# A change to a kernel

A Trainium2 kernel in Tile for eight cores. Each change is traced through the code before it is run; then its result is given, and at the end why.

## The inputs

From the reference program:

~~~python
kernel_name = 'mk_adj_resnorm_d4_adj_r2_c8e243'
~~~

The reference program's inputs, by name, type and shape, before any split over the cores:

~~~text
x: bfloat16 [4096, 64]
adj: bfloat16 [4096, 4096]
L0_gnn_W: bfloat16 [64, 64]
L0_gnn_b: bfloat16 [64]
L1_gnn_W: bfloat16 [64, 128]
L2_gnn_W: bfloat16 [64, 64]
L2_gnn_Theta: bfloat16 [64, 64]
L2_gnn_Wq: bfloat16 [64, 64]
L2_gnn_bq: bfloat16 [64]
L2_gnn_Wv: bfloat16 [64, 64]
L2_gnn_bv: bfloat16 [64]
L3_gnn_weight: bfloat16 [64, 64]
L3_gnn_bias: bfloat16 [64]
~~~

## The kernel

This version passes the check below. Parts that the changes do not touch are left out, as marked.

~~~python
import math
import concourse.bass as bass
from concourse import mybir
from concourse.masks import make_identity
F32 = mybir.dt.float32
BF = mybir.dt.bfloat16
Alu = mybir.AluOpType
Act = mybir.ActivationFunctionType
AX = mybir.AxisListType.X
GROUPS = [list(range(8))]
I16 = mybir.dt.int16
ENG = mybir.EngineType
STEP = 128.0
W_SCALE = 2.0**27
def input_shard_spec():
    return {}
def kernel(tc, ins, outs):
    nc = tc.nc
    out = outs[0]
    adj, x = ins["adj"], ins["x"]
    V, S, G, PE, SY = nc.vector, nc.scalar, nc.gpsimd, nc.tensor, nc.sync
    pid = SY.partition_id()
    row0 = pid * 512
    gpid = G.partition_id()
    import contextlib
    with contextlib.ExitStack() as st:
        pool = st.enter_context(tc.sbuf_pool(name="sb", bufs=1))
        sm = st.enter_context(tc.sbuf_pool(name="sm", bufs=1))
        pbig = st.enter_context(tc.psum_pool(name="pbig", bufs=2))
        ptr = st.enter_context(tc.psum_pool(name="ptr", bufs=2))
        pmm = st.enter_context(tc.psum_pool(name="pmm", bufs=1))
        psm = st.enter_context(tc.psum_pool(name="psm", bufs=1))
        st.enter_context(tc.manual_schedule(engines={ENG.PE, ENG.DVE, ENG.Activation, ENG.Pool}))
        def gather(dst, src, pattern="R p f -> S p R f"):
            with tc.collective(replica_groups=GROUPS, shared_outs=[dst], sems=1) as cc:
                (recv,) = cc.sems
                kw = {"rearrange": pattern} if " S" in pattern.split("->")[0] else {"repeat": pattern}
                inc = cc.remote_dma_broadcast_einops(dst, src, remote_sem=recv, **kw)
                cc.wait_inc(recv, inc, acquire=[dst])
        def gather2(dsts, srcs, patterns=("R p f -> S p R f",) * 2):
            with tc.collective(replica_groups=GROUPS, shared_outs=dsts, sems=2) as cc:
                incs = []
                for d, z, q, pattern in zip(dsts, srcs, cc.sems, patterns):
                    kw = {"rearrange": pattern} if " S" in pattern.split("->")[0] else {"repeat": pattern}
                    incs.append(cc.remote_dma_broadcast_einops(d, z, remote_sem=q, **kw))
                for d, q, inc in zip(dsts, cc.sems, incs):
                    cc.wait_inc(q, inc, acquire=[d])
        S.preload_act_table_set("natural_log_exp_and_others")
        A = [pool.tile([128, 4096], BF, name=f"A{t}") for t in range(4)]
        xall = pool.tile([128, 32, 64], BF, name="xall", tag="xg", bufs=1)
        xown = pool.tile([128, 4, 64], BF, name="xown")
        nc.scalar.dma_start(out=xall[:], in_=x[:, :].rearrange("(T p) f -> p T f", p=128))
        W0 = pool.tile([128, 64], BF, name="w_W0")
        for a in range(2):
            nc.scalar.dma_start(out=W0[64 * a : 64 * a + 64, :], in_=ins["L0_gnn_W"][:, :])
        def load_A(t):
            for h in range(2):
                SY.dma_start(
                    out=A[t][:, h * 2048 : (h + 1) * 2048],
                    in_=adj[bass.ds(row0 + t * 128, 128), h * 2048 : (h + 1) * 2048],
                )
        def load(name, shape, src):
            w = pool.tile(shape, BF, name="w_" + name)
            G.dma_start(out=w[:], in_=src)
            return w
        load_A(0)
        load_A(1)
        SY.dma_start(out=xown[:], in_=x[bass.ds(row0, 512), :].rearrange("(t p) f -> p t f", p=128))
        load_A(2)
        load_A(3)
        B = pool.tile([128, 32, 512], BF, name="B")
        def load_B(q):
            SY.dma_start(
                out=B[:, 4 * q : 4 * q + 4, :],
                in_=adj[q * 512 : (q + 1) * 512, bass.ds(row0, 512)].rearrange("(T p) c -> p T c", p=128),
            )
        for q in range(3):
            load_B(q)
        ident = pool.tile([128, 128], BF, name="ident")
        make_identity(nc, ident[:])
        identf = pool.tile([128, 128], F32, name="identf")
        make_identity(nc, identf[:])
        ones = pool.tile([128, 128], BF, name="ones")
        G.memset(ones[:], 1.0)
        part = pool.tile([128, 128], BF, name="part")
        G.memset(part[:], 1.0 / 8192)
        epsc = pool.tile([128, 1], F32, name="epsc")
        G.memset(epsc[:], 1e-5)
        WW = pool.tile([64, 128], F32, name="WW")
        cen = pool.tile([64, 64], BF, name="cen")
        V.tensor_scalar(cen[:], ident[0:64, 0:64], -1.0 / 64, None, op0=Alu.add)
        epsw = pool.tile([128, 1], F32, name="epsw")
        G.memset(epsw[:], 1e-5 / W_SCALE / W_SCALE)
        tri = pool.tile([128, 128], BF, name="tri")
        G.memset(tri[:], -STEP)
        G.affine_select(out=tri[:], in_=tri[:], pattern=[[-1, 128]], compare_op=Alu.is_gt, fill=0.0, base=0, channel_multiplier=1)
        V.scalar_tensor_tensor(out=tri[:], in0=ident[:], scalar=100 * STEP, in1=tri[:], op0=Alu.mult, op1=Alu.add)
        uwin = pool.tile([128, 64], BF, name="uwin")
        G.memset(uwin[:, 0:32], 1.0)
        G.memset(uwin[:, 32:64], 0.0)
        xaug = pool.tile([128, 32, 65], BF, name="xaug", tag="asb")
        G.memset(xaug[:, :, 64:65], 1.0)
        b0 = load("b0", [128, 64], ins["L0_gnn_b"][:].unsqueeze(0).to_broadcast([128, 64]))
        W1 = load("W1", [64, 128], ins["L1_gnn_W"][:, :])
# ... lines 105 to 109 left out
        Wq = pool.tile([65, 64], BF, name="w_Wq")
        G.dma_start(out=Wq[0:64, :], in_=ins["L2_gnn_Wq"][:, :])
        G.dma_start(out=Wq[64:65, :], in_=ins["L2_gnn_bq"][:].unsqueeze(0))
        res = pool.tile([65, 64], BF, name="res")
        G.dma_start(out=res[64:65, :], in_=ins["L3_gnn_bias"][:].unsqueeze(0))
        G8 = pool.tile([128, 4160], BF, name="G8")
        G.memset(G8[64:128, :], 0.0)
        QT = pool.tile([128, 512], BF, name="QT")
        G.memset(QT[64:128, :], 0.0)
        AT = pool.tile([128, 32, 512], BF, name="AT")
        HT = pool.tile([128, 32, 512], BF, name="HT")
        p0 = pmm.tile([128, 4, 65], F32, name="p0", tag="mm")
        def flip0(n):
            t, g = n // 4, n % 4
            wide = n % 2 == 0
            tp = (pbig if wide else ptr).tile([128, 8, 128], BF, name="tpw" if wide else "tp", tag="big" if wide else "tr")
            for k in range(8):
                T = g * 8 + k
                PE.transpose(tp[:, k, :], A[t][:, T * 128 : (T + 1) * 128], ident[:])
            dst = AT[:, g * 8 : g * 8 + 8, t * 128 : (t + 1) * 128]
            if n % 5 in (1, 3) and n < 15:
                S.activation(dst, tp[:], Act.Copy)
            else:
                V.tensor_copy(dst, tp[:])
        def agg0(n):
            t, g = n // 4, n % 4
            for T in range(8 * g, 8 * g + 8):
                PE.matmul(p0[:, t, :], lhsT=AT[:, T, t * 128 : (t + 1) * 128], rhs=xaug[:, T, :], start=(T == 0), stop=(T == 31))
        def xT_of(g):
            pt = ptr.tile([128, 8, 128], BF, name="pt", tag="tr")
            for k in range(8):
                T = 16 * g + 2 * k
                PE.transpose(pt[:, k, :], xall[:, T : T + 2, :].rearrange("p a f -> p (a f)"), ident[:])
            xT0 = HT[:, 2 * g : 2 * g + 2, :].rearrange("p a (k i) -> p (a k) i", i=128)
            V.tensor_copy(xT0, pt[:])
            return xT0
        def h0_of(g, xT0):
            ph = pbig.tile([128, 16, 64], F32, name="ph", tag="big")
            for a in range(2):
                for k in range(8):
                    PE.matmul(ph[:, a * 8 + k, :], lhsT=xT0[64 * a : 64 * a + 64, k, :], rhs=W0[64 * a : 64 * a + 64, :], start=True, stop=True)
            for a in range(2):
                dst = xaug[:, 16 * g + a : 16 * g + 16 : 2, 0:64]
                if a:
                    V.tensor_copy(dst, ph[:, a * 8 : a * 8 + 8, :])
                else:
                    S.activation(dst, ph[:, a * 8 : a * 8 + 8, :], Act.Copy)
        xTs = [xT_of(0), xT_of(1)]
        flip0(0)
        h0_of(0, xTs[0])
        flip0(1)
        h0_of(1, xTs[1])
        xb = pool.tile([128, 4, 64], F32, name="xb")
        V.tensor_tensor(out=xb[:], in0=xown[:], in1=b0[:].unsqueeze(1).to_broadcast([128, 4, 64]), op=Alu.add)
        def ln_start(y, k, ps=None):
            z = y[:, 2 * k : 2 * k + 2, :] if ps is None else ps
            sq = sm.tile([128, 2, 64], F32, name="ln_q", tag="ln_q", bufs=2)
            S.activation(sq[:], z, Act.Square)
            s_ = sm.tile([128, 2], F32, name="ln_s", tag="ln_s", bufs=2)
            V.tensor_reduce(out=s_[:], in_=z, axis=AX, op=Alu.add)
            v = sm.tile([128, 2], F32, name="ln_v", tag="ln_v", bufs=2)
            V.tensor_reduce(out=v[:], in_=sq[:], axis=AX, op=Alu.add)
            m2 = sm.tile([128, 2], F32, name="ln_m2", tag="ln_m2", bufs=2)
            V.scalar_tensor_tensor(out=m2[:], in0=s_[:], scalar=1.0 / 64, in1=s_[:], op0=Alu.mult, op1=Alu.mult)
            V.tensor_tensor(out=v[:], in0=v[:], in1=m2[:], op=Alu.subtract)
            return s_, v
        def ln_rstd(v, eps=None):
            S.activation(v[:], v[:], Act.Ln, bias=(eps or epsc)[:], scale=1.0 / 64)
            S.activation(v[:], v[:], Act.Exp, scale=-0.5)
        def ln_out(out, y, k, s_, v, ps=None):
            h = slice(2 * k, 2 * k + 2)
            c = sm.tile([128, 2, 64], F32, name="ln_c", tag="ln_c", bufs=2)
            V.scalar_tensor_tensor(out=c[:], in0=s_[:].unsqueeze(2).to_broadcast([128, 2, 64]), scalar=-1.0 / 64, in1=y[:, h, :] if ps is None else ps, op0=Alu.mult, op1=Alu.add)
            V.tensor_tensor(out=out[:, h, :], in0=c[:], in1=v[:].unsqueeze(2).to_broadcast([128, 2, 64]), op=Alu.mult)
        def ln_matmul(y, k, fill_y, w, n, after, qp=(pmm, "mm")):
            h = slice(2 * k, 2 * k + 2)
            fill_y(k)
            s_, v = ln_start(y, k)
            yield
            tT = psm.tile([64, 2, 128], F32, name="tT", tag="sm")
            for u in range(2):
                PE.transpose(tT[:, u, :], y[:, 2 * k + u, :], identf[:])
            yT = sm.tile([64, 256], BF, name="yT", tag="yT", bufs=2)
            S.activation(yT[:].rearrange("f (u i) -> f u i", u=2), tT[:], Act.Copy)
            ln_rstd(v)
            yield
            q = qp[0].tile([128, 2, n], F32, name="lnq", tag=qp[1])
            for u in range(2):
                PE.matmul(q[:, u, :], lhsT=yT[:, u * 128 : (u + 1) * 128], rhs=w, start=True, stop=True)
            after(k, q, v)
            yield s_, v
        def run(*steps):
            for z in steps:
                r = next(z)
            return r
        def bc(v):
            return v[:].unsqueeze(2).to_broadcast([128, 2, 64])
        y = sm.tile([128, 4, 64], F32, name="y", tag="y")
        rdeg = pool.tile([128, 4], F32, name="rdeg")
        x1a = sm.tile([128, 4, 64], F32, name="x1a", tag="xnd")
        w1c = pool.tile([64, 128], BF, name="w1c")
        wvc = pool.tile([64, 64], BF, name="wvc")
        w3c = pool.tile([64, 64], BF, name="w3c")
        def y_0(k):
            h = slice(2 * k, 2 * k + 2)
            V.tensor_tensor(out=y[:, h, :], in0=p0[:, h, 0:64], in1=xb[:, h, :], op=Alu.add)
            V.tensor_scalar(rdeg[:, h], p0[:, h, 64], 1.0, None, op0=Alu.max)
        def halves(name):
            xg = pool.tile([128, 2, 8, 128], BF, name=name, tag="xg", bufs=1)
            return xg
        def send(xg, k, xs):
            gather(xg[:, k, :, :], xs[:].rearrange("p u f -> p (u f)"))
        def load_B_after(qs, g):
            for q in qs:
                V.tensor_copy(B[0:1, 4 * q, 0:1], g)
                load_B(q)
        held = []
        def send_pair(xg, k, xs):
            held.append(xs[:].rearrange("p u f -> p (u f)"))
            if k == 1:
                gather2([xg[:, 0, :, :], xg[:, 1, :, :]], held[-2:])
        def rhs_of(xg):
            return lambda k, r, u: xg[:, k, r, 64 * u : 64 * u + 64]
        def spmm_tiles(name):
            return [pbig.tile([128, 2, 512], F32, name=f"{name}{b}", tag="big") for b in range(2)]
        def spmm(P, lhsT, rhs, k, b):
            for w in range(2):
                t = 2 * b + w
                for r in range(8):
                    for u in range(2):
                        T = 4 * r + 2 * k + u
                        PE.matmul(P[b][:, w, 0:64], lhsT=lhsT[:, T, t * 128 : (t + 1) * 128], rhs=rhs(k, r, u), start=(k == 0 and r + u == 0), stop=(k == 1 and r + u == 8))
        def ones_row():
            xT = pool.tile([65, 512], BF, name="xT", tag="rowb")
            G.memset(xT[64:65, :], 1.0)
            return xT
        def warm(n, d=None, w=512):
            if d is None:
                d = ptr.tile([128, 512], F32, name="warm", tag="tr")
            for _ in range(n):
                PE.matmul(d[:, 0:w], lhsT=ident[:], rhs=A[0][:, 0:w], start=True, stop=True)
        def own_T(xt, mid=None, xT=None):
            xT = xT or ones_row()
            p = psm.tile([64, 4, 128], BF, name="oT", tag="sm")
            for t in range(4):
                PE.transpose(p[:, t, :], xt[:, t, :], ident[:])
            if mid:
                mid()
            V.tensor_copy(xT[0:64, :].rearrange("f (t i) -> f t i", t=4), p[:])
            return xT
        xg1 = halves("xg1")
        def after_0(k, q, v):
            ys = sm.tile([128, 2, 64], BF, name="y1s", tag="ys", bufs=2)
            V.tensor_tensor(out=ys[:], in0=q[:, :, 64:128], in1=bc(v), op=Alu.mult)
            send(xg1, k, ys)
            load_B_after([(3,), (4, 5, 6, 7)][k], ys[0:1, 0, 0:1])
            V.tensor_tensor(out=x1a[:, 2 * k : 2 * k + 2, :], in0=q[:, :, 0:64], in1=bc(v), op=Alu.mult)
        def weight_products():
            tW = psm.tile([64, 5, 64], BF, name="tW", tag="sm")
            PE.transpose(tW[:, 0, :], W1[:, 0:64], ident[0:64, 0:64])
            PE.transpose(tW[:, 1, :], W1[:, 64:128], ident[0:64, 0:64])
            PE.transpose(tW[:, 2, :], W2[:], ident[0:64, 0:64])
            PE.transpose(tW[:, 3, :], W3[:], ident[0:64, 0:64])
            wT = pool.tile([64, 4, 64], BF, name="wT")
            V.tensor_copy(wT[:], tW[:, 0:4, :])
            return wT
        def weight_products2(wT):
            prod = psm.tile([64, 5, 64], F32, name="prod", tag="sm")
            PE.matmul(prod[:, 0, :], lhsT=wT[:, 2, :], rhs=Th[:], start=True, stop=True)
            PE.matmul(prod[:, 1:3, :], lhsT=cen[:], rhs=wT[:, 0:2, :], start=True, stop=True)
            PE.matmul(prod[:, 3, :], lhsT=cen[:], rhs=Wv[:], start=True, stop=True)
            PE.matmul(prod[:, 4, :], lhsT=wT[:, 3, :], rhs=cen[:], start=True, stop=True)
            S.activation(WW[:, 0:64], W2[:], Act.Copy)
            S.activation(w1c[:].rearrange("k (a f) -> k a f", a=2), prod[:, 1:3, :], Act.Copy)
            V.tensor_copy(WW[:, 64:128], prod[:, 0, :])
            V.tensor_copy(wvc[:], prod[:, 3, :])
            V.tensor_copy(wT[:, 3, :], prod[:, 4, :])
        def weight_products3(wT):
            prod = psm.tile([64, 64], F32, name="prod3", tag="sm")
            PE.matmul(prod[:], lhsT=cen[:], rhs=wT[:, 3, :], start=True, stop=True)
            V.tensor_copy(w3c[:], prod[:])
        c0 = [ln_matmul(y, k, y_0, w1c[:], 128, after_0, (psm, "sm")) for k in range(2)]
        x1 = pool.tile([128, 4, 64], F32, name="x1", tag="xa")
        for n in range(2, 16):
            flip0(n)
            if n >= 4:
                agg0(n - 4)
            if n == 8:
                wT = weight_products()
            if n == 9:
                weight_products2(wT)
            if n == 10:
                weight_products3(wT)
            if n == 11:
                run(c0[0])
            if n == 13:
                run(c0[0])
            if n == 15:
                s0, v0 = run(c0[0])
        for n in range(12, 16):
            agg0(n)
        run(c0[1], c0[1])
        s1, v1 = run(c0[1])
        V.reciprocal(rdeg[:], rdeg[:])
        ln_out(x1, y, 0, s0, v0)
        ln_out(x1, y, 1, s1, v1)
        yl = sm.tile([128, 4, 64], F32, name="y1", tag="y")
        def y_1(k):
            h = slice(2 * k, 2 * k + 2)
            V.tensor_tensor(out=yl[:, h, :], in0=P1[k][:, :, 0:64], in1=rdeg[:, h].unsqueeze(2).to_broadcast([128, 2, 64]), op=Alu.mult)
            V.tensor_tensor(out=yl[:, h, :], in0=yl[:, h, :], in1=x1a[:, h, :], op=Alu.add)
            V.scalar_tensor_tensor(out=yl[:, h, :], in0=yl[:, h, :], scalar=0.0, in1=x1[:, h, :], op0=Alu.max, op1=Alu.add)
        xgv = None
        def after_1(k, q, v):
            vs = sm.tile([128, 2, 64], BF, name="vs", tag="ys", bufs=2)
            tmp = sm.tile([128, 2, 64], F32, name="vt", tag="ln_c", bufs=2)
            V.tensor_tensor(out=tmp[:], in0=q[:], in1=bc(v), op=Alu.mult)
            V.tensor_tensor(out=vs[:], in0=tmp[:], in1=bvb[:].unsqueeze(1).to_broadcast([128, 2, 64]), op=Alu.add)
            send_pair(xgv, k, vs)
        P1 = spmm_tiles("p1")
        c1 = [ln_matmul(yl, k, y_1, wvc[:], 64, after_1) for k in range(2)]
        r1 = rhs_of(xg1)
        spmm(P1, AT, r1, 0, 0)
        spmm(P1, AT, r1, 0, 1)
        spmm(P1, AT, r1, 1, 0)
        run(c1[0])
        spmm(P1, AT, r1, 1, 1)
        xgv = halves("xgv")
        run(c1[0])
# ... lines 339 to 344 left out
        s1, v1 = run(c1[1])
        ATi = AT[:].bitcast(I16)
        car = pool.tile([128, 512], BF, name="car")
        G.memset(car[:], 0.0)
        warm(8)
        def w_mask(q):
            V.tensor_scalar(AT[:, 4 * q : 4 * q + 4, :], AT[:, 4 * q : 4 * q + 4, :], 0.0, None, op0=Alu.not_equal)
        cnt = {}
        def w_count(Ts):
            if Ts[0] == 0:
                cnt["p"] = ptr.tile([128, 4, 32], F32, name="pcn", tag="tr")
                PE.matmul(cnt["p"][:], lhsT=QT[64:65, 0:128], rhs=QT[64:65, 0:128], start=True, stop=False)
            for T in Ts:
                for t in range(4):
                    PE.matmul(cnt["p"][:, t, :], lhsT=AT[:, T, t * 128 : (t + 1) * 128], rhs=uwin[:, 32 - T : 64 - T], start=False, stop=(T == 31 and t == 3))
            if Ts[-1] == 31:
                cnt["n"] = sm.tile([128, 4, 32], BF, name="cn", tag="xnd")
                S.activation(cnt["n"][:], cnt["p"][:], Act.Copy, scale=-STEP)
        def w_carry():
            pcr = ptr.tile([32, 4, 128], BF, name="pcr", tag="tr")
            for t in range(4):
                PE.transpose(pcr[:, t, :], cnt["n"][:, t, :], ident[:])
            S.activation(car[0:32, :].rearrange("a (t i) -> a t i", t=4), pcr[:], Act.Copy)
        x2 = pool.tile([128, 4, 64], F32, name="x2", tag="x2")
        ln_out(x2, yl, 0, s0, v0)
        ln_out(x2, yl, 1, s1, v1)
        x2b = sm.tile([128, 4, 64], BF, name="x2b", tag="xs")
        S.activation(x2b[:], x2[:], Act.Copy)
        bm = pool.tile([65, 1], F32, name="bm")
        V.tensor_reduce(out=bm[64:65, :], in_=res[64:65, :], axis=AX, op=Alu.add)
        G.tensor_scalar(bm[64:65, :], bm[64:65, :], 1.0 / 64, None, op0=Alu.mult)
        w_mask(0)
# ... lines 377 to 379 left out
        def w_start(n, pool=ptr, tag="tr"):
            for T in range(w_done[0], min(w_done[0] + n, 32)):
                pk = pool.tile([128, 512], F32, name="pk", tag=tag)
                PE.matmul(pk[:], lhsT=tri[:], rhs=AT[:, T, :], start=True, stop=False)
                PE.matmul(pk[:], lhsT=ident[:, T : T + 1].to_broadcast([128, 128]), rhs=car[:], start=False, stop=True)
                w_open.append((T, pk))
            w_done[0] = min(w_done[0] + n, 32)
        def w_end(on_dve=False):
            while w_open:
                T, pk = w_open.pop(0)
                if on_dve and (on_dve > 1 or T % 2):
                    V.tensor_scalar(ATi[:, T, :], pk[:], 0.0, None, op0=Alu.max)
                else:
                    S.activation(ATi[:, T, :], pk[:], Act.Relu)
        def w_wide(pool=pbig, tag="big", on_dve=True):
            T = w_done[0]
            pk = pool.tile([128, 512], F32, name="pk2", tag=tag)
            PE.matmul(pk[:], lhsT=tri[:], rhs=AT[:, T, :], start=True, stop=False)
            PE.matmul(pk[:], lhsT=ident[:, T : T + 1].to_broadcast([128, 128]), rhs=car[:], start=False, stop=True)
            if on_dve:
                V.tensor_scalar(ATi[:, T, :], pk[:], 0.0, None, op0=Alu.max)
            else:
                S.activation(ATi[:, T, :], pk[:], Act.Relu)
            w_done[0] += 1
        def w_fill(n, on_dve=False):
            for _ in range(n):
                w_start(1)
                w_end(on_dve)
        Hp = [pool.tile([128, 4096], BF, name=f"Hp{t}") for t in range(4)]
# ... lines 409 to 412 left out
        def allmax(src, scale, local, fill=None):
            m = sm.tile([128, 1], F32, name="am", tag="am")
            V.tensor_reduce(out=m[:], in_=src, axis=AX, op=Alu.max, negate=True)
            dg = sm.tile([128, 128], BF, name="dg", tag="dg")
            V.tensor_scalar(dg[:], ident[:], m[:], None, op0=Alu.mult)
            p = psm.tile([128, 128], F32, name="amp", tag="sm")
# ... lines 419 to 422 left out
            r = sm.tile([128, 1], F32, name="amr", tag="amr")
            V.tensor_reduce(out=r[:], in_=p[:], axis=AX, op=Alu.min)
            return r
        def all_sum(name, m, r, s):
            w = sm.tile([128, 1], F32, name="ws", tag="ws")
            S.activation(w[:], m[:], Act.Exp, bias=r[:], scale=-1.0)
            p = psm.tile([128, 1], F32, name=name, tag="sm")
            PE.matmul(p[:], lhsT=w[:].to_broadcast([128, 128]), rhs=s[:], start=True, stop=True)
            return p
        Tn = pool.tile([128, 4, 65], BF, name="Tn")
        G.memset(Tn[:, :, 64:65], 1.0)
        cmT = pool.tile([128, 128], BF, name="cmT")
        G.memset(cmT[:], 0.0)
        xno = pool.tile([128, 2, 512], BF, name="xno")
        G.memset(xno[:], 0.0)
        x, xbf = x2, x2b
        for it in range(2):
# ... lines 440 to 442 left out
            sq = sm.tile([128, 4, 64], F32, name="sqx", tag="y")
            S.activation(sq[:], x[:], Act.Square)
            ss = sm.tile([128, 4], F32, name="ss", tag="ss")
# ... lines 446 to 448 left out
            nrm = pool.tile([128, 4], F32, name="nrm", tag="nrm")
# ... lines 450 to 452 left out
            rin = sm.tile([128, 4], F32, name="rin", tag="rin")
            V.tensor_scalar(rin[:], nrm[:], 1e-8, None, op0=Alu.max)
            V.reciprocal(rin[:], rin[:])
            xn = sm.tile([128, 2, 2, 64], BF, name="xn", tag="yT", bufs=2)
            for h in range(2):
                G.tensor_tensor(out=xn[:, :, h, :], in0=x[:, 2 * h : 2 * h + 2, :], in1=rin[:, 2 * h : 2 * h + 2].unsqueeze(2).to_broadcast([128, 2, 64]), op=Alu.mult)
            xnd = sm.tile([128, 4, 2, 64], BF, name="xnd", tag="xnd")
            for h in range(2):
                G.tensor_copy(xnd[:, 2 * h : 2 * h + 2, :, :], xn[:, :, h, :].unsqueeze(2).to_broadcast([128, 2, 2, 64]))
            efs = pool.tile([64, 512], BF, name="efs", tag="efs")
            gtg = G8[:, 0:4096].rearrange("p (k r c) -> p k r c", k=2, c=256)
            ges = [None] * 4
            pgs = [pbig.tile([128, 64], F32, name=f"pg{b}", tag="big") for b in range(2)]
            pgs += [ptr.tile([128, 64], F32, name=f"pg{b}", tag="tr") for b in (2, 3)]
            def edge_features(k, cb, only=None):
                for r in range(8) if only is None else (only,):
                    for u in range(2):
                        PE.matmul(pgs[cb][:], lhsT=B[:, 4 * r + 2 * k + u, cb * 128 : (cb + 1) * 128], rhs=xgv[:, k, r, 64 * u : 64 * u + 64], start=(k == 0 and r + u == 0), stop=(k == 1 and r + u == 8))
            def ef_copy(cb):
                ges[cb] = sm.tile([128, 64], BF, name="ge", tag="ge", bufs=2)
                V.tensor_copy(ges[cb][:], pgs[cb][:])
            def ef_T(cb):
                pe2 = psm.tile([64, 128], BF, name="pe2", tag="sm")
                PE.transpose(pe2[:], ges[cb][:], ident[:])
                V.tensor_copy(efs[:, cb * 128 : (cb + 1) * 128], pe2[:])
                if cb % 2:
                    gather(gtg[0:64, cb // 2, :, :], efs[:, (cb - 1) * 128 : (cb + 1) * 128])
            if it:
                w_fill(1)
                pq = psm.tile([64, 512], F32, name="pq", tag="sm")
                PE.matmul(pq[:], lhsT=Wq[:], rhs=xT[:], start=True, stop=True)
                S.activation(QT[0:64, :], pq[:], Act.Copy, scale=0.125)
            for r in range(8):
                for cb in range(2):
# ... lines 487 to 491 left out
            if it == 0:
                pq = psm.tile([64, 512], F32, name="pq", tag="sm")
                PE.matmul(pq[:], lhsT=Wq[:], rhs=xT[:], start=True, stop=True)
                S.activation(QT[0:64, :], pq[:], Act.Copy, scale=0.125)
            for r in range(8):
                if r == 3:
# ... lines 498 to 511 left out
            def columns_of_x():
                pxf = psm.tile([64, 4, 128], F32, name="pxf", tag="sm")
                for t in range(4):
                    PE.transpose(pxf[:, t, :], x[:, t, :], identf[:])
                S.activation(xTf.rearrange("f a (b i) -> f (a b) i", b=2), pxf[:], Act.Copy)
            pc = pmm.tile([128, 32], F32, name="pc", tag="mm")
            PE.matmul(pc[:], lhsT=QT[64:65, 0:128], rhs=QT[64:65, 0:32], start=True, stop=False)
            class Rows:
                pass
            def row_max(z, eng):
                z.nm = sm.tile([128, 1], F32, name="nm", tag="nm", bufs=2)[:]
                if z.n == 4:
                    V.tensor_reduce(out=z.nm, in_=z.nx[:], axis=AX, op=Alu.min)
                else:
                    eng.tensor_scalar(z.nm, z.nx[:, 0:1], z.nx[:, 1:2], z.nx[:, z.n - 1 : z.n], op0=Alu.min, op1=Alu.min)
            def row_f(z):
                S.activation(z.f[:, : z.n], z.nx[:, : z.n], Act.Exp, bias=z.nm, scale=-1.0)
            def chunks(product, cols, view, out_exp, hooks, groups):
                pbs = {}
                def issue(n):
                    t, c = n // 4, n % 4
                    pb = pbig.tile([128, 1024], F32, name="pb", tag="big")
                    product(pb, t, c)
                    pbs[n] = pb
                def below(eng, t, g, cs):
                    z = R[t]
                    if len(cs) == 4:
                        V.tensor_reduce(out=z.nx[:, 0:1], in_=z.mx[:], axis=AX, op=Alu.max, negate=True)
                    elif len(cs) == 2:
                        eng.tensor_scalar(z.nx[:, g : g + 1], z.mx[:, cs[0] : cs[0] + 1], z.mx[:, cs[1] : cs[1] + 1], -1.0, op0=Alu.max, op1=Alu.mult)
                    else:
                        eng.tensor_scalar(z.nx[:, g : g + 1], z.mx[:, cs[0] : cs[0] + 1], -1.0, None, op0=Alu.mult)
                def exponentials(t, g, cs):
                    z = R[t]
                    e = cols(Hp[t][:], *cs)
                    S.activation(out_exp(e), e, Act.Exp, bias=z.nx[:, g : g + 1], accum_out=z.es[:, g : g + 1])
# ... lines 548 to 551 left out
                R = []
                for n in range(16):
                    t, c = n // 4, n % 4
                    if c == 0:
# ... lines 556 to 558 left out
                        for k in ("mx", "nx", "es", "f", "fs"):
                            setattr(z, k, sm.tile([128, 4], F32, name=k, tag=k, bufs=2))
                        R.append(z)
                    z = R[t]
                    V.tensor_tensor_reduce(out=cols(Hp[t][:], c), in0=view(pbs[n][:]), in1=cols(A[t][:], c), op0=Alu.mult, op1=Alu.max, scale=1.0, scalar=-3.0e38, accum_out=z.mx[:, c : c + 1])
                    eng = G if n < 15 else V
                    for g, cs in enumerate(z.groups):
                        if cs[-1] == c:
                            if n == 15:
                                hooks(n, R, True)
                            below(eng, t, g, cs)
                            if n == 15 and z.n > 1:
                                row_max(z, eng)
                            exponentials(t, g, cs)
                            if n == 15 and z.n > 1:
                                row_f(z)
                    if n < 15:
                        hooks(n, R, True)
                        if c == 3 and z.n > 1:
                            row_max(z, eng)
                            row_f(z)
                    if n + 2 < 16:
                        issue(n + 2)
                    hooks(n, R, False)
                return R
            def row_sum(z):
                z.tot = sm.tile([128, 1], F32, name="tot", tag="tot", bufs=2)
                V.tensor_tensor_reduce(out=z.fs[:, : z.n], in0=z.f[:, : z.n], in1=z.es[:, : z.n], op0=Alu.mult, op1=Alu.add, scale=1.0, scalar=0.0, accum_out=z.tot[:])
            later = []
            asend = sm.tile([128, 32], F32, name="asend", tag="asend")
            own = sm.tile([128, 32], F32, name="own", tag="own")
            wn = sm.tile([128, 4], F32, name="wn", tag="wn")
            G.memset(own[:], 0.0)
            T0 = pool.tile([128, 4, 64], F32, name="T0", tag="T0")
            q2s = {}
            def structural(k):
                if k == 0:
                    q2s["p"] = psm.tile([128, 4, 128], F32, name="q2", tag="sm")
                q2 = q2s["p"]
                for t in (k,):
                    PE.matmul(q2[:, t, :], lhsT=xTf[:, t // 2, t % 2 * 128 : t % 2 * 128 + 128], rhs=WW[:], start=True, stop=True)
            def norms(step):
                xw = q2s.get("w")
                if step == 0:
                    xw = q2s["w"] = sm.tile([128, 4, 64], F32, name="xw", tag="y")
                    S.activation(xw[:], q2s["p"][:, :, 0:64], Act.Square)
                elif step == 1:
                    V.tensor_reduce(out=wn[:], in_=xw[:], axis=AX, op=Alu.add)
                    V.tensor_scalar(wn[:], wn[:], 1e-16, None, op0=Alu.max)
                else:
                    S.activation(wn[:], wn[:], Act.Ln)
                    S.activation(wn[:], wn[:], Act.Exp, scale=0.5)
            for t in range(4):
                later.append(lambda t=t: structural(t))
            for step in range(3):
                later.append(lambda step=step: norms(step))
                for _ in range(2 - step if it else int(step == 1)):
                    later.append(lambda: None)
            def column_sums(t, z, w):
                def part(q):
                    for T in range(8 * q, 8 * q + 8):
                        c = 2 * (T % 4 // 2) + T // 16
                        g = [n for n, cs in enumerate(z.groups) if c in cs][0]
                        PE.matmul(pc[:, T : T + 1], lhsT=Hp[t][:, T * 128 : (T + 1) * 128], rhs=w[:, g : g + 1], start=False, stop=(t == 3 and T == 31))
                for q in range(4):
                    later.append(lambda q=q: part(q))
            def weights(t, z):
                wb = sm.tile([128, 4], BF, name="wb", tag="wb", bufs=2)
                if t == 3:
                    row_sum(z)
                    V.reciprocal(z.tot[:], z.tot[:])
                    V.tensor_scalar(wb[:, : z.n], z.f[:, : z.n], z.tot[:], None, op0=Alu.mult)
                else:
                    G.tensor_tensor(out=z.fs[:, 0 : z.n], in0=z.f[:, 0 : z.n], in1=z.es[:, 0 : z.n], op=Alu.mult)
                    if z.n == 3:
                        G.tensor_tensor(out=z.fs[:, 0:1], in0=z.fs[:, 0:1], in1=z.fs[:, 2:3], op=Alu.add)
                    G.tensor_tensor(out=z.fs[:, 2:3], in0=z.fs[:, 0:1], in1=z.fs[:, 1:2], op=Alu.add)
                    def scale():
                        V.reciprocal(z.fs[:, 3:4], z.fs[:, 2:3])
                        G.tensor_scalar(wb[:, 0 : z.n], z.f[:, 0 : z.n], z.fs[:, 3:4], None, op0=Alu.mult)
                    later.append(scale)
                column_sums(t, z, wb)
            def att_cols(z, c, d=None):
                v = z.rearrange("p (r k c) -> p r k c", k=2, c=256)
                if d is None:
                    return v[:, 4 * (c % 2) : 4 * (c % 2) + 4, c // 2, :]
                return v[:, :, c // 2, :]
            def att_product(pb, t, c):
                if it == 0 or c + 4 * t > 8:
                    warm(1, pb, 192)
                for h in range(2):
                    r = 4 * (c % 2) + 2 * h
                    PE.matmul(pb[:, h * 512 : (h + 1) * 512], lhsT=QT[:, t * 128 : (t + 1) * 128], rhs=gtg[:, c // 2, r : r + 2, :], start=True, stop=True)
            xns = sm.tile([128, 256], BF, name="xns", tag="yT", bufs=2)
            def normalized_columns():
                pn = ptr.tile([128, 6, 128], BF, name="pn", tag="tr")
                for a in range(2):
                    PE.transpose(pn[:, a, :], xn[:, a, :, :].rearrange("p h f -> p (h f)"), ident[:])
                for t in range(4):
                    PE.transpose(pn[:, 2 + t, :], xnd[:, t, :, :].rearrange("p d f -> p (d f)"), ident[:])
                S.activation(xns[:].rearrange("p (a i) -> p a i", a=2), pn[:, 0:2, :], Act.Copy)
                for k in range(2):
                    S.activation(xno[64 * k : 64 * k + 64, k, :].rearrange("p (a i) -> p a i", a=4), pn[64 * k : 64 * k + 64, 2:6, :], Act.Copy)
            def att_hooks(n, R, early):
                if n == -1:
# ... lines 664 to 668 left out
                t, c = n // 4, n % 4
                for _ in range(1 if n < 9 else 2):
                    if later:
                        later.pop(0)()
                if c == 1 and t:
                    weights(t - 1, R[t - 1])
                if n in (5, 8, 11, 14):
                    warm(1 + n // 14)
            R = chunks(
# ... lines 678 to 687 left out
            spare = pbig.tile([128, 512], F32, name="warm", tag="big")
            if it:
# ... lines 690 to 692 left out
                warm(4, spare)
            else:
                for q in (5, 6, 7):
                    w_mask(q)
                w_count(range(20))
            xng = pool.tile([128, 8, 256], BF, name="xng", tag="xng")
            weights(3, R[3])
            for z in later:
                z()
            S.activation(T0[:], q2s["p"][:, :, 64:128], Act.Copy)
            V.tensor_tensor(out=asend[:], in0=pc[:], in1=own[:], op=Alu.add)
            ag = pool.tile([128, 8, 32], F32, name="ag", tag="ag")
            gather2([ag[:], xng[:]], [asend[:], xns[:]])
            if it:
                w_fill(2)
                warm(5, spare)
            else:
                w_count(range(20, 32))
                w_carry()
                warm(1, spare)
            imp = sm.tile([128, 32], F32, name="imp", tag="imp")
            V.tensor_reduce(out=imp[:], in_=ag[:].rearrange("p r c -> p c r"), axis=AX, op=Alu.add)
            eis = sm.tile([128, 1], F32, name="eis", tag="eis")
            cm = sm.tile([128, 32], F32, name="cm", tag="cm")
            mi = sm.tile([128, 1], F32, name="mi", tag="mi")
            def local(m):
                G.tensor_scalar(mi[:], m[:], 1.0 / 8192, None, op0=Alu.mult)
                S.activation(cm[:], imp[:], Act.Exp, bias=mi[:], scale=1.0 / 8192, accum_out=eis[:])
            nmx = allmax(imp[:], part, local)
            impT = ptr.tile([32, 128], F32, name="impT", tag="tr")
# ... lines 723 to 726 left out
            iT = sm.tile([32, 128], F32, name="iT", tag="iT")
            S.activation(iT[:], impT[:], Act.Exp, bias=nmx[0:32, :], scale=1.0 / 8192)
            ei = sm.tile([128, 32], F32, name="ei", tag="ei")
# ... lines 730 to 735 left out
            def mask_T(q):
                prs[q] = (psm if q == 2 else ptr).tile([128, 4, 128], F32, name="pr", tag="sm" if q == 2 else "tr")
                for i in range(4):
                    r, a = 2 * q + i // 2, i % 2
                    for h in range(2):
                        T = 4 * r + 2 * h + a
                        PE.matmul(prs[q][64 * h : 64 * h + 64, i, :], lhsT=ident[:, T : T + 1].to_broadcast([128, 64]), rhs=cmT[:], start=True, stop=True)
                if q > 1:
                    prb = sm.tile([128, 4, 128], BF, name="prb", tag=("y", "xnd")[q - 2])
                    S.activation(prb[:], prs[q][:], Act.Copy)
                    prs[q] = prb
            def mask_cols(q):
                (G if q > 1 else V).tensor_tensor(out=xng[:, 2 * q : 2 * q + 2, :], in0=xng[:, 2 * q : 2 * q + 2, :], in1=prs[q][:].rearrange("p (r a) i -> p r (a i)", a=2), op=Alu.mult)
            for q in (0, 1, 2):
                mask_T(q)
            for q in (0, 1, 2):
                mask_cols(q)
            toff = sm.tile([128, 4], F32, name="toff", tag="toff")
            conn = pool.tile([128, 4], F32, name="conn", tag="conn")
            def flip_steps(t, g, wide=False):
                tp = (pbig if wide else ptr).tile([128, 8, 128], BF, name="tpw" if wide else "tp", tag="big" if wide else "tr")
                for k in range(8):
                    T = g * 8 + k
                    PE.transpose(tp[:, k, :], Hp[t][:, T * 128 : (T + 1) * 128], ident[:])
                yield
                dst = HT[:, g * 8 : g * 8 + 8, t * 128 : (t + 1) * 128]
                if (t, g) in ((0, 3), (3, 1), (3, 3)):
                    V.tensor_copy(dst, tp[:])
                else:
                    S.activation(dst, tp[:], Act.Copy)
                yield
            def flip(t, g, wide=False):
                for _ in flip_steps(t, g, wide):
                    pass
            def limits(t, z):
                d = sm.tile([128, 1], F32, name="fs", tag="fs", bufs=2)
                (G if t < 2 else V).tensor_tensor(out=d[:], in0=toff[:, t : t + 1], in1=z.nx[:, 0:1], op=Alu.subtract)
                S.activation(z.f[:, 0:1], z.es[:, 0:1], Act.Ln)
                tts[t] = sm.tile([128, 1], F32, name="tt", tag="tt", bufs=2)
                S.activation(tts[t][:], z.f[:, 0:1], Act.Identity, bias=d[:])
            tts = {}
            def threshold(t):
                if t < 2:
                    V.tensor_scalar(Hp[t][:], Hp[t][:], tts[t][:], None, op0=Alu.is_ge)
                    for g in range(4):
                        G.tensor_tensor(out=Hp[t][:, g * 1024 : (g + 1) * 1024], in0=Hp[t][:, g * 1024 : (g + 1) * 1024], in1=A[t][:, g * 1024 : (g + 1) * 1024], op=Alu.mult)
                else:
                    V.scalar_tensor_tensor(out=Hp[t][:], in0=Hp[t][:], scalar=tts[t][:], in1=A[t][:], op0=Alu.is_ge, op1=Alu.mult, accum_out=conn[:, t : t + 1])
            def cos_hooks(n, R, early):
# ... lines 785 to 808 left out
            def cos_cols(z, c, *more):
                return z.rearrange("p (T i) -> p T i", i=128) if more else z[:, 1024 * c : 1024 * c + 1024]
            def cos_product(pb, t, c):
                warm(1, pb, 256)
                for k in range(2):
                    for r in range(2):
                        PE.matmul(pb[:, 512 * r + 256 * k : 512 * r + 256 * k + 256], lhsT=xno[:, k, t * 128 : (t + 1) * 128], rhs=xng[:, 2 * c + r, :], start=True, stop=True)
            R = chunks(
# ... lines 817 to 824 left out
            acc2 = psm.tile([128, 512], F32, name="acc2", tag="sm")
            def row_sums(t):
                for T in range(32):
                    PE.matmul(acc2[:, t : t + 1], lhsT=HT[:, T, t * 128 : (t + 1) * 128], rhs=ones[:, 0:1], start=(T == 0), stop=(T == 31))
# ... lines 829 to 846 left out
            zs = sm.tile([128, 4], F32, name="zs", tag="zs")
            V.tensor_tensor(out=zs[:], in0=conn[:], in1=nrm[:], op=Alu.mult)
            zg = pool.tile([128, 8, 4], F32, name="zg", tag="zg")
            gather(zg[:], zs[:])
            dv = pool.tile([128, 4], F32, name="dv", tag="dv")
# ... lines 852 to 855 left out
            fac = sm.tile([128, 4], F32, name="fac", tag="fac")
            asb = pool.tile([128, 2, 8, 2, 65], BF, name="asb", tag="asb")
            V.scalar_tensor_tensor(out=fac[:], in0=conn[:], scalar=0.0, in1=dv[:], op0=Alu.is_gt, op1=Alu.mult)
            V.scalar_tensor_tensor(out=fac[:], in0=toff[:], scalar=1.0, in1=fac[:], op0=Alu.is_lt, op1=Alu.mult)
            warm(4, psm.tile([128, 512], F32, name="warm", tag="sm"))
            spare = pmm.tile([128, 512], F32, name="warm", tag="mm")
            ez = sm.tile([128, 32], F32, name="ez", tag="ei")
            ezs = sm.tile([128, 1], F32, name="ezs", tag="ezs")
            mz = []
            def local(m):
                mz.append(m)
                S.activation(ez[:], zg[:].rearrange("p r t -> p (r t)"), Act.Exp, bias=m[:], accum_out=ezs[:])
            def fill():
                next(f2)
                warm(1, spare)
# ... lines 871 to 873 left out
            eo = sm.tile([128, 4], F32, name="eo", tag="eo")
# ... lines 875 to 877 left out
            nmask = sm.tile([128, 4], F32, name="nmask", tag="nmask")
# ... lines 879 to 885 left out
            def edge_sums(k):
                for a in range(2):
                    pa = pbig.tile([128, 2, 512], F32, name="pa", tag="big")
                    for r in range(4 * a, 4 * a + 4):
                        for u in range(2):
                            T = 4 * r + 2 * k + u
                            for t in range(4):
                                PE.matmul(pa[:, r % 4 // 2, 130 * (r % 2) + 65 * u : 130 * (r % 2) + 65 * u + 65], lhsT=Hp[t][:, T * 128 : (T + 1) * 128], rhs=Tn[:, t, :], start=(t == 0), stop=(t == 3))
                    dst = asb[:, k, 4 * a : 4 * a + 4, :, :].rearrange("p (b r) u f -> p b (r u f)", b=2)
                    if a:
                        S.activation(dst, pa[:, :, 0:260], Act.Copy)
                    else:
                        V.tensor_copy(dst, pa[:, :, 0:260])
                return asb[:, k, :, :, :].rearrange("p r u f -> p r (u f)")
            def edge_total(k):
                pr2 = psm.tile([128, 2, 65], F32, name="pr2", tag="sm")
                for r in range(8):
                    PE.matmul(pr2[:].rearrange("p u f -> p (u f)"), lhsT=ident[:], rhs=ar[:, k, r, :], start=(r == 0), stop=(r == 7))
                de = sm.tile([128, 2], F32, name="de", tag="de", bufs=2)
                V.tensor_scalar(de[:], pr2[:, :, 64], 1e-6, None, op0=Alu.max)
                V.reciprocal(de[:], de[:])
                an = sm.tile([128, 2, 64], BF, name="an", tag="ys", bufs=2)
                V.tensor_tensor(out=an[:], in0=pr2[:, :, 0:64], in1=de[:].unsqueeze(2).to_broadcast([128, 2, 64]), op=Alu.mult)
                return an[:].rearrange("p u f -> p (u f)")
# ... lines 910 to 921 left out
            PM = spmm_tiles("pm")
# ... lines 923 to 926 left out
            def relu_dv(out, k):
                V.scalar_tensor_tensor(out=out, in0=PM[k][:, :, 0:64], scalar=0.0, in1=dv[:, 2 * k : 2 * k + 2].unsqueeze(2).to_broadcast([128, 2, 64]), op0=Alu.max, op1=Alu.mult)
            xn_ = pool.tile([128, 4, 64], F32, name="xmsg", tag="xmsg")
            if it == 0:
                xmb = sm.tile([128, 4, 64], BF, name="xmb", tag="xs")
                xT = ones_row()
                xgv = halves("xgv")
                def v_first(k):
                    relu_dv(xmb[:, 2 * k : 2 * k + 2, :], k)
                def v_T(k):
                    oT = psm.tile([64, 2, 128], BF, name="oT2", tag="sm")
                    for u in range(2):
                        PE.transpose(oT[:, u, :], xmb[:, 2 * k + u, :], ident[:])
                    V.tensor_copy(xT[0:64, 256 * k : 256 * k + 256].rearrange("f (u i) -> f u i", u=2), oT[:])
                def v_send(k):
                    pv = pmm.tile([128, 2, 64], F32, name="pv", tag="mm")
                    for u in range(2):
                        PE.matmul(pv[:, u, :], lhsT=xT[0:64, 256 * k + 128 * u : 256 * k + 128 * u + 128], rhs=Wv[:], start=True, stop=True)
                    vs = sm.tile([128, 2, 64], BF, name="vs", tag="ys", bufs=2)
                    V.tensor_tensor(out=vs[:], in0=pv[:], in1=bvb[:].unsqueeze(1).to_broadcast([128, 2, 64]), op=Alu.add)
                    send_pair(xgv, k, vs)
# ... lines 948 to 959 left out
        y3 = sm.tile([128, 4, 64], F32, name="y2", tag="y")
        def y_2(k):
            h = slice(2 * k, 2 * k + 2)
            relu_dv(xn_[:, h, :], k)
            V.tensor_tensor(out=y3[:, h, :], in0=xn_[:, h, :], in1=x2[:, h, :], op=Alu.add)
        xg3 = halves("xg3")
        def after_2(k, q, v):
            ss3 = sm.tile([128, 2, 64], BF, name="s3s", tag="ys", bufs=2)
            V.tensor_tensor(out=ss3[:], in0=q[:], in1=bc(v), op=Alu.mult)
            send_pair(xg3, k, ss3)
        x3 = pool.tile([128, 4, 64], F32, name="x3", tag="xa")
        x3b = sm.tile([128, 4, 64], BF, name="x3b", tag="xs")
        def x3_half(k, s_, v):
            ln_out(x3, y3, k, s_, v)
            G.tensor_copy(x3b[:, 2 * k : 2 * k + 2, :], x3[:, 2 * k : 2 * k + 2, :])
        def w_pairs(*shared):
            for both in shared:
                T = w_done[0]
# ... lines 978 to 980 left out
                pk = pbig.tile([128, 2, 512], F32, name="pk2", tag="big")
                for u in range(w):
                    PE.matmul(pk[:, u, :], lhsT=tri[:], rhs=AT[:, T + u, :], start=True, stop=False)
                    PE.matmul(pk[:, u, :], lhsT=ident[:, T + u : T + u + 1].to_broadcast([128, 128]), rhs=car[:], start=False, stop=True)
                if both and w == 2:
                    S.activation(ATi[:, T, :], pk[:, 0, :], Act.Relu)
                    V.tensor_scalar(ATi[:, T + 1, :], pk[:, 1, :], 0.0, None, op0=Alu.max)
                else:
                    S.activation(ATi[:, T : T + w, :], pk[:, 0:w, :], Act.Relu)
                w_done[0] += w
        c2 = [ln_matmul(y3, k, y_2, w3c[:], 64, after_2) for k in range(2)]
        run(c2[0])
        spmm(PM, HT, ra, 1, 1)
        G.tensor_scalar(res[64:65, :], res[64:65, :], bm[64:65, :], 1.0 / W_SCALE, op0=Alu.subtract, op1=Alu.mult)
        G.tensor_scalar(res[0:64, :], ident[0:64, 0:64], 1.0 / W_SCALE, None, op0=Alu.mult)
        x3T = ones_row()
        run(c2[0])
        w_start(2)
        run(c2[1])
        s0, v0 = run(c2[0])
        run(c2[1])
        w_end()
        w_start(1, pbig, "big")
        s1, v1 = run(c2[1])
        w_end()
        x3_half(0, s0, v0)
        x3_half(1, s1, v1)
        w_pairs(1)
        w_start(2)
        w_end(True)
        w_pairs(*[1] * 16)
        P3 = spmm_tiles("p3")
        def last(k, b):
            for w in range(2):
                t = 2 * b + w
                if k == 1:
                    PE.matmul(P3[b][:, w, 0:64], lhsT=x3T[:, t:512:4], rhs=res[:], start=False, stop=False)
                for r in range(8):
                    for u in range(2):
                        PE.matmul(P3[b][:, w, 0:64], lhsT=AT[:, 4 * r + 2 * k + u, t:512:4], rhs=xg3[:, k, r, 64 * u : 64 * u + 64], start=(k == 0 and r + u == 0), stop=(k == 1 and r + u == 8))
        xg4 = halves("xg4")
        for k in range(2):
            last(0, k)
            if k == 0:
                own_T(x3b, None, x3T)
            last(1, k)
            ps = P3[k][:, :, 0:64]
            v_ = sm.tile([128, 2], F32, name="ln_v", tag="ln_v", bufs=2)
            sq = sm.tile([128, 2, 64], F32, name="ln_q", tag="ln_q", bufs=2)
            for u in range(2):
                S.activation(sq[:, u, :], ps[:, u, :], Act.Square, accum_out=v_[:, u : u + 1])
            ln_rstd(v_, epsw)
            x4 = sm.tile([128, 2, 64], BF, name="x4", tag="ys", bufs=2)
            V.tensor_tensor(out=x4[:], in0=ps, in1=bc(v_), op=Alu.mult)
            send(xg4, k, x4)
            SY.dma_start(out=out[:, :].rearrange("(r p k u) f -> k p r (u f)", r=8, k=2, u=2)[k], in_=xg4[:, k, :, :])
~~~

## The check

Each version is built for the chip and then run in the instruction-level simulator with its race detector on. The run must end, and the outputs must be finite and agree with the reference within bounds. A version can fail by a data race, a semaphore race, a deadlock, NaN or inf, wrong values, a read of memory that it has not written, or a refusal by the build. The simulator fills memory that was never written with NaN and refuses most reads of bytes that still belong to an earlier tile. Tile gives a tile its slot at its first write; tiles of one tag take their slots in the order in which the code first writes them, while other ready work may be reordered; a deadlock over slots is found when the kernel is built.

## Change 1, to the kernel above

~~~diff
--- before.py
+++ after.py
@@ -49,7 +49,6 @@
         A = [pool.tile([128, 4096], BF, name=f"A{t}") for t in range(4)]
         xall = pool.tile([128, 32, 64], BF, name="xall", tag="xg", bufs=1)
         xown = pool.tile([128, 4, 64], BF, name="xown")
-        nc.scalar.dma_start(out=xall[:], in_=x[:, :].rearrange("(T p) f -> p T f", p=128))
         W0 = pool.tile([128, 64], BF, name="w_W0")
         for a in range(2):
             nc.scalar.dma_start(out=W0[64 * a : 64 * a + 64, :], in_=ins["L0_gnn_W"][:, :])
@@ -64,6 +63,8 @@
             G.dma_start(out=w[:], in_=src)
             return w
         load_A(0)
+        for g in range(2):
+            SY.dma_start(out=xall[:, 16 * g : 16 * g + 16, :], in_=x[2048 * g : 2048 * g + 2048, :].rearrange("(T p) f -> p T f", p=128))
         load_A(1)
         SY.dma_start(out=xown[:], in_=x[bass.ds(row0, 512), :].rearrange("(t p) f -> p t f", p=128))
         load_A(2)
@@ -147,18 +148,20 @@
             ph = pbig.tile([128, 16, 64], F32, name="ph", tag="big")
             for a in range(2):
                 for k in range(8):
-                    PE.matmul(ph[:, a * 8 + k, :], lhsT=xT0[64 * a : 64 * a + 64, k, :], rhs=W0[64 * a : 64 * a + 64, :], start=True, stop=True)
+                    PE.matmul(ph[:, 2 * k + a, :], lhsT=xT0[64 * a : 64 * a + 64, k, :], rhs=W0[64 * a : 64 * a + 64, :], start=True, stop=True)
             for a in range(2):
-                dst = xaug[:, 16 * g + a : 16 * g + 16 : 2, 0:64]
+                dst = xaug[:, 16 * g + 8 * a : 16 * g + 8 * a + 8, 0:64]
                 if a:
                     V.tensor_copy(dst, ph[:, a * 8 : a * 8 + 8, :])
                 else:
                     S.activation(dst, ph[:, a * 8 : a * 8 + 8, :], Act.Copy)
-        xTs = [xT_of(0), xT_of(1)]
         flip0(0)
-        h0_of(0, xTs[0])
         flip0(1)
-        h0_of(1, xTs[1])
+        xT0 = xT_of(0)
+        flip0(2)
+        h0_of(0, xT0)
+        flip0(3)
+        xT1 = xT_of(1)
         xb = pool.tile([128, 4, 64], F32, name="xb")
         V.tensor_tensor(out=xb[:], in0=xown[:], in1=b0[:].unsqueeze(1).to_broadcast([128, 4, 64]), op=Alu.add)
         def ln_start(y, k, ps=None):
@@ -290,10 +293,13 @@
             V.tensor_copy(w3c[:], prod[:])
         c0 = [ln_matmul(y, k, y_0, w1c[:], 128, after_0, (psm, "sm")) for k in range(2)]
         x1 = pool.tile([128, 4, 64], F32, name="x1", tag="xa")
-        for n in range(2, 16):
+        aggs = {n: [n - 4] for n in range(5, 12)} | {4: [], 5: [0, 1], 12: [8, 9], 13: [10], 14: [11, 12], 15: [13]}
+        for n in range(4, 16):
             flip0(n)
-            if n >= 4:
-                agg0(n - 4)
+            if n == 4:
+                h0_of(1, xT1)
+            for m in aggs[n]:
+                agg0(m)
             if n == 8:
                 wT = weight_products()
             if n == 9:
@@ -306,7 +312,7 @@
                 run(c0[0])
             if n == 15:
                 s0, v0 = run(c0[0])
-        for n in range(12, 16):
+        for n in (14, 15):
             agg0(n)
         run(c0[1], c0[1])
         s1, v1 = run(c0[1])
@@ -1013,11 +1019,11 @@
         def last(k, b):
             for w in range(2):
                 t = 2 * b + w
-                if k == 1:
-                    PE.matmul(P3[b][:, w, 0:64], lhsT=x3T[:, t:512:4], rhs=res[:], start=False, stop=False)
                 for r in range(8):
                     for u in range(2):
-                        PE.matmul(P3[b][:, w, 0:64], lhsT=AT[:, 4 * r + 2 * k + u, t:512:4], rhs=xg3[:, k, r, 64 * u : 64 * u + 64], start=(k == 0 and r + u == 0), stop=(k == 1 and r + u == 8))
+                        PE.matmul(P3[b][:, w, 0:64], lhsT=AT[:, 4 * r + 2 * k + u, t:512:4], rhs=xg3[:, k, r, 64 * u : 64 * u + 64], start=(k == 0 and r + u == 0), stop=False)
+                if k == 1:
+                    PE.matmul(P3[b][:, w, 0:64], lhsT=x3T[:, t:512:4], rhs=res[:], start=False, stop=True)
         xg4 = halves("xg4")
         for k in range(2):
             last(0, k)
~~~

### Trace

1. The diff, hunk by hunk.
 - Loads: `xall` leaves the ScalarE queue and becomes two SP loads, of T 0..15 and T 16..31, after `load_A(0)`.
 - `h0_of`: the PSUM slot changes from `a * 8 + k` to `2 * k + a`; the `xaug` destinations become runs of eight T instead of every second T.
 - Prologue: `flip0(0..3)`, both `xT_of` and `h0_of(0)` are reordered (tags "big" and "tr").
 - Flip loop: starts at 4; `h0_of(1, xT1)` moves to n == 4; table `aggs` places `agg0` (p0, tag "mm"); the tail becomes agg0(14), agg0(15).
 - `last`: the bias matmul moves from the front to the end of k == 1, and takes the stop flag.

2. Loads. For g=0, rows 0..2047 rearranged with p=128 give 16 T blocks, into `xall[:, 0:16, :]`; for g=1, rows 2048..4095 go into T 16..31. All 32 T are written. `xT_of(0)` reads T up to 15 and `xT_of(1)` T 16 to 31, each after its writer in the code. `W0` keeps its own ScalarE loads. Coverage and shapes agree.

3. Values in `h0_of`. `xT_of` transposes `xall[:, T : T + 2, :]` with T = 16g+2k, so rows 64a.. of `xT0[:, k, :]` hold block 16g+2k+a. The new slot is 2k+a, so slot s holds T = 16g+s. Copy a=0 moves slots 0..7 to T 16g..16g+7, copy a=1 slots 8..15 to 16g+8..16g+15. For k=0, a=1 that is slot 1, T=16g+1; for k=7, a=1 slot 15, T=16g+15. The arithmetic is right.

4. PSUM banks in `h0_of`. `ph` is [128, 16, 64] F32, or 4096 bytes, two banks: slots 0..7 in the first, 8..15 in the second. Before, `a * 8 + k` put all of a=0 in the first bank and all of a=1 in the second. Now a=0 writes slots 0,2,4,6 (first bank, k=0..3), then 8,10,12,14 (second, k=4..7). Then a=1 writes 1,3,5,7 (first) and 9,11,13,15 (second). Both banks receive writes from both values of a.

5. Which row tiles are these? The operands are `xT0[64 * a : 64 * a + 64, k, :]` and `W0[64 * a : 64 * a + 64, :]`: K=64, starting at partition 0 or 64. So a=0 uses array rows 0..63 and a=1 rows 64..127: two row tiles of one tiling mode, both with M=128 and output on all four quadrants. The Trainium skill's PSUM page says that different row tiles may not access one bank at the same time, that software must synchronise them, and that a breach raises a collision or gives wrong sums. Does anything order them here?

6. Candidates for an order. All sixteen matmuls are on `PE`, with no engine instruction between a=0 and a=1 and no wait added: the evacuations come after both loops. Two writes of TensorE into one tile get queue order only, and that is not enough across row tiles. The TensorE page says that matmuls on distinct row groups run concurrently, starting about 4 ns apart. They complete in program order, but that does not keep their writes apart. The nearest pair in one bank is a=0,k=3 (slot 6) with a=1,k=0 (slot 1), with four a=0 matmuls of 64 columns between. These lie on the other row tile and on the second bank, so they are spacing and not a wait. Likewise a=0,k=7 (slot 14) and a=1,k=4 (slot 9) share the second bank with four a=1 matmuls between. The pair is unordered, though the spacing may keep it apart in a given timing. Each output is 64 fp32 columns.

7. Is the same pattern elsewhere in the printed code? `mask_T` uses K=128 with different output partitions, hence column tiles. `w_count` mixes `QT[64:65, ...]` with K=128, which covers the same rows, so those are not two row tiles of one mode. `weight_products` stays on rows 0..63. None of these closes step 6.

8. Slots. Tag "big" in order: flip0(0), flip0(2), ph(0), flip0(4), ph(1), flip0(6); each tile has its copy before the tile two later is written. Tag "tr": flip0(1), xT0, flip0(3), xT1, flip0(5). Each is evacuated in code order by V or S, on data already issued. No cycle arises.

9. `agg0`. Expanded: n=4 none; 5: 0,1; 6: 2; 7: 3; 8: 4; then 5, 6, 7 up to n=11; 12: 8,9; 13: 10; 14: 11,12; 15: 13; tail 14, 15. Every index occurs once, in rising order. `agg0(0)` and `agg0(1)` read T 0..15 from h0_of(0); `agg0(2)` reads T 16..23, after h0_of(1) at n=4. `start` at T == 0 of a new t comes after the previous t reached T=31, so no open group loses its bits. `run(c0[0])` at n=11 needs t=0,1, that is agg0(0..7), issued by then; for t=2 agg0(8) follows `y_0(0)`, and the ordinary write-after-read dependency on p0 applies.

10. `last`. For k=0 the first matmul has start, in its own bank per w (`P3[b]` is [128, 2, 512]). For k=1 sixteen matmuls accumulate, then the bias with stop. `own_T(x3b, None, x3T)` runs after `last(0, 0)` and before `last(1, 0)`, the first reader of `x3T`. One group, one start, one stop: sound.

11. Weighing. Loads, values, slots, aggregation and the final group close. What stays open is step 6: row tiles 0..63 and 64..127 write the same banks of `ph` with only queue order between them, where the old layout gave each its own bank. It is met early, in `h0_of(0)`. The forecast is a PSUM bank conflict reported as a race; the residual doubt is that four matmuls of spacing may keep the accesses apart for the detector.

Verdict before the run: it fails with a data race (chance of passing: 24 in 100).

### Result

The version failed with a data race.

~~~text
concourse.bass_interp.WorkerRaceCondition: Worker process crashed during simulation: 1 (exit code 1), 2 (exit code 1), 3 (exit code 1), 4 (exit code 1), 5 (exit code 1), 6 (exit code 1), 7 (exit code 1), 8 (exit code 1)
Worker 1 raised bass_rust.PsumBankConflict: PSUM bank conflict (core 0): PE WRITE(ph_239) and the earlier PE WRITE(ph_239) both use PSUM bank 0, partitions 0-31, and nothing orders them: the earlier instruction is PE instruction #72 and engine PE is only synchronized with PE instructions through #48. PSUM collision: two Tensor Engine matmuls from different row tiles (stationary operands at SBUF partitions 0 and 64, tiling mode 64x128) write the same PSUM bank quadrant (partitions 0-127 and 0-127) without ordering. The PE array runs different row tiles of one tiling mode concurrently; on trn2 t [cut]
Prior Instruction I-243 :  PE Matmult out=[dt.float32@ph_239_set+384:[[1024, 128], [1, 64]]] in=[dt.bfloat16@w_W0_125_set:[[64, 64], [1, 64]], dt.bfloat16@HT_197_set+384:[[16384, 64], [1, 128]]] start_tensor_calc=True stop_tensor_calc=True tile_size=(64, 128) tile_position=(0, 0) ldweights=False  layer=timed_kernel
Current Instruction I-248 :  PE Matmult wait:S[DMAHW2_88]>=16 out=[dt.float32@ph_239_set+64:[[1024, 128], [1, 64]]] in=[dt.bfloat16@w_W0_125_set+4096:[[64, 64], [1, 64]], dt.bfloat16@HT_197_set+1048576:[[16384, 64], [1, 128]]] start_tensor_calc=True stop_tensor_calc=True tile_size=(64, 128) tile_position=(64, 0) ldweights=False  layer=timed_kernel
Prior Instruction Traceback:
File "kernel.py", line 162, in kernel
h0_of(0, xT0)
File "kernel.py", line 151, in h0_of
PE.matmul(ph[:, 2 * k + a, :], lhsT=xT0[64 * a : 64 * a + 64, k, :], rhs=W0[64 * a : 64 * a + 64, :], start=True, stop=True)
~~~

## Trying a fix

Steps 4 to 6 found it. I-243 at `ph_239_set+384` is slot 6, row tile 0; I-248 at `+64` is slot 1, row tile 64. I-248's DMA wait does not order them: PE is synchronized only through #48, and I-243 is #72. Each `a` needs its own bank.

~~~diff
--- before.py
+++ after.py
@@ -149,7 +149,7 @@
             for a in range(2):
                 for k in range(8):
-                    PE.matmul(ph[:, 2 * k + a, :], lhsT=xT0[64 * a : 64 * a + 64, k, :], rhs=W0[64 * a : 64 * a + 64, :], start=True, stop=True)
+                    PE.matmul(ph[:, a * 8 + k, :], lhsT=xT0[64 * a : 64 * a + 64, k, :], rhs=W0[64 * a : 64 * a + 64, :], start=True, stop=True)
             for a in range(2):
-                dst = xaug[:, 16 * g + 8 * a : 16 * g + 8 * a + 8, 0:64]
+                dst = xaug[:, 16 * g + a : 16 * g + 16 : 2, 0:64]
                 if a:
                     V.tensor_copy(dst, ph[:, a * 8 : a * 8 + 8, :])
~~~

Slots 0..7 now hold only `a=0` and slots 8..15 only `a=1`, so each bank of `ph` has one row tile. Slot `8a+k` goes to T 16g+a+2k, so the values stay right. No tile or byte is added. The split loads, the new order of flips, `aggs` and the late bias matmul remain; steps 2 and 8 to 10 found them sound, which leaves a small risk of a hidden fault. Chance of passing: 90 in 100.

The patched version passed the check.

The pass confirms that one bank per value of `a` closes the reported conflict, and shows no second fault behind it; it was not run on a chip. The patch cures the fault and adds no order. It gives up the change's runs of eight T: both copies write every second T of `xaug` again. The split loads, the new order, `aggs` and the late bias matmul remain; no run tested any of them alone.

## Why change 1 failed

Different row tiles of one tiling mode may not write the same quadrant of one PSUM bank at the same time, and queue order on TensorE does not keep them apart. The rule is in the message and on the skill's PSUM page. Before the change the index `a * 8 + k` protected these lines: it gave each row tile its own bank.

A chip could show the fault too: the page reports error 1004 for such writes at four or more fp32 columns, and these write 64. This spacing on a chip is not run.

The trace in hindsight. The forecast was right. Steps 4 to 6 decided it, and step 6 even named the reported pair and recounts correctly: k=4..7 of a=0 lie between. The result settles its doubt: four matmuls of spacing did not hide the pair from the detector.

One phrase is too wide: step 6 says "no wait added", but the message shows the later matmul waiting on a semaphore. That is a DMA semaphore, and here it does not order that matmul after the earlier one, since PE is still synchronized only through #48; the conclusion of the step stands. The slot order that step 8 gives for "big" and "tr" matches the code, and the patched version's pass agrees with what steps 8 to 10 found sound.

To carry over. When a change re-indexes the PSUM output of matmuls whose operands start at different partitions, list which row tile writes each 2 KiB bank and which quadrants it writes; two row tiles of one tiling mode that write the same quadrant of one bank need an order beyond the PE queue.
